# A change to a kernel

A Trainium2 kernel in raw Bass. Each change is traced through the code before it is run; then its result is given, and at the end why.

## The inputs

From the reference program:

~~~python
kernel_name = 'mk_pixart_seq_d4_seqx_r4_32abc5'
~~~

The reference program's inputs, by name, type and shape:

~~~text
x: float32 [16, 256, 256]
cond_1024: float32 [16, 256]
ctx_1024: float32 [16, 77, 256]
mask_BxS2_bf1: bool [16, 77]
mask_SxS_bk0: bool [256, 256]
L0_xcond_adaLN_W: float32 [256, 2304]
L0_xcond_adaLN_b: float32 [2304]
L0_xcond_norm1_w: float32 [256]
L0_xcond_qkv_W: float32 [256, 768]
L0_xcond_attn_out_W: float32 [256, 256]
L0_xcond_normc_w: float32 [256]
L0_xcond_cq_W: float32 [256, 256]
L0_xcond_ck_W: float32 [256, 256]
L0_xcond_cv_W: float32 [256, 256]
L0_xcond_co_W: float32 [256, 256]
L0_xcond_norm2_w: float32 [256]
L0_xcond_mlp_W1: float32 [256, 1024]
L0_xcond_mlp_b1: float32 [1024]
L0_xcond_mlp_W2: float32 [1024, 256]
L0_xcond_mlp_b2: float32 [256]
L1_xcond_Wq: float32 [256, 256]
L1_xcond_bq: float32 [256]
L1_xcond_Wkv: float32 [256, 512]
L1_xcond_bkv: float32 [512]
L1_xcond_Wp: float32 [256, 256]
L1_xcond_bp: float32 [256]
L1_xcond_Wss_q: float32 [256, 512]
L1_xcond_bss_q: float32 [512]
L1_xcond_Wss_kv: float32 [256, 512]
L1_xcond_bss_kv: float32 [512]
L2_xcond_W_mod: float32 [256, 1536]
L2_xcond_b_mod: float32 [1536]
L2_xcond_W_qkv: float32 [256, 768]
L2_xcond_b_qkv: float32 [768]
L2_xcond_W_proj: float32 [256, 256]
L2_xcond_b_proj: float32 [256]
L2_xcond_W_qc: float32 [256, 256]
L2_xcond_b_qc: float32 [256]
L2_xcond_W_kvc: float32 [256, 512]
L2_xcond_b_kvc: float32 [512]
L2_xcond_W_cproj: float32 [256, 256]
L2_xcond_b_cproj: float32 [256]
L2_xcond_W_mlp1: float32 [256, 1024]
L2_xcond_b_mlp1: float32 [1024]
L2_xcond_W_mlp2: float32 [1024, 256]
L2_xcond_b_mlp2: float32 [256]
L3_xcond_ln1_w: float32 [512, 256]
L3_xcond_ln1_b: float32 [512]
L3_xcond_ln2_w: float32 [512, 256]
L3_xcond_ln2_b: float32 [512]
L3_xcond_ln3_w: float32 [512, 256]
L3_xcond_ln3_b: float32 [512]
L3_xcond_qkv_w: float32 [768, 256]
L3_xcond_sa_out_w: float32 [256, 256]
L3_xcond_q_w: float32 [256, 256]
L3_xcond_k_w: float32 [256, 256]
L3_xcond_v_w: float32 [256, 256]
L3_xcond_ca_out_w: float32 [256, 256]
L3_xcond_ffn_w1: float32 [1024, 256]
L3_xcond_ffn_b1: float32 [1024]
L3_xcond_ffn_w2: float32 [256, 1024]
L3_xcond_ffn_b2: float32 [256]
~~~

## The kernel

This version passes the check below. Parts that the changes do not touch are left out, as marked.

~~~python
from contextlib import ExitStack
import concourse.bass as bass
from concourse import mybir
F32 = mybir.dt.float32
F32R = mybir.dt.float32r
BF16 = mybir.dt.bfloat16
U8 = mybir.dt.uint8
ALU = mybir.AluOpType
ACT = mybir.ActivationFunctionType
AX_X = mybir.AxisListType.X
P = 128
B, S, D = 16, 256, 256
H, HD = 16, 16
CTX = 77
CTXP = CTX + 1
FF = 4 * D
TC = S // P
FC = D // P
FFC = FF // P
PAIRS = H // 2
SCALE = HD ** -0.5
MASKED = 2.0 ** 120
VW = 32
VC = HD + 1
HG = P // VW
NG = H // HG
HALVES = 2
PER_HALF = NG // HALVES
SLOTS = 6
# ... lines 30 to 35 left out
QUERIES = 4
CROSS = 3
GATES = 2
OWN = 2
# ... lines 40 to 75 stand in the diff
HOP = {"pe": 0.29, "act": 0.21, "dve": 0.14, "pool": 0.12, "sp": 0.1}
TABLE = 1.28
ISSUE = {"ldw": 2.5, "zq": 0.63, "lh": 1.26, "ll": 0.63, "sd": 0.63}
TILES = {"S": "rows", "ST": "rows", "W": "columns"}
# ... lines 80 to 82 left out
    whole, mask, context = blk.whole, 1 if blk.mask else 0, not blk.whole and j == 1
# ... lines 84 to 114 left out
    def __init__(self, job, k, blk, name, j, eng, after, fill):
        self.job, self.li, self.seq, self.slot = job, job // B, job % B, job % SLOTS
        self.k, self.blk, self.name, self.j, self.eng, self.fill = k, blk, name, j, eng, fill
        self.after = [a for a in after if a is not None]
        self.before, self.cost = [], cost(blk, name, j)
        self.takes, self.gives = rings_of(blk, name, j)
        self.buf = self.n = None
        self.prior, self.got, self.times = {}, {}, {}
def rings_of(blk, name, j):
    takes, gives = (), ()
# ... lines 125 to 152 left out
    if name == "ldx":
        takes += ("x_in",)
# ... lines 155 to 160 stand in the diff
    if name == "W" and j == NG - 1:
        gives += ("own",) if blk.whole else ("cross",)
    if name == "pv":
        takes, gives = takes + ("back",), gives + ("gen",)
# ... lines 165 to 173 left out
class Program:
    def __init__(self):
        self.step, self.steps, self.ends, self.weights = {}, [], {}, {}
        for job in range(len(LAYERS) * B):
            self.job_steps(job)
        for st in self.steps:
            for a in st.after:
                a.before.append(st)
        for st in reversed(self.steps):
            st.rank = st.cost + HOP[st.eng] + max([b.rank for b in st.before if b.job == st.job], default=0.0)
        self.run()
    def add(self, job, k, blk, name, j, eng, after, fill=None):
        st = Step(job, k, blk, name, j, eng, after, fill)
        self.step[job, k, name, j] = st
# ... lines 188 to 208 stand in the diff
            ln = add("ln", 0, "dve", [last, left])
            nx = add("nx", 0, "dve", [add("rs", 0, "pool", [ln])])
            xT = add("xT", 0, "pe", [nx])
            xe = add("xe", 0, "act", [xT], xT)
            xb = add("xb", 0, "pool", [nx, ready, gate, None if k else kept]) if blk.out_bias else None
# ... lines 214 to 226 stand in the diff
            up = add("up", j, "pe", [xe, ready])
            ups.append(add("ge", j, "act", [up], up))
        for c in range(TC):
# ... lines 230 to 242 stand in the diff
            qkv = add("qkv", 1, "pe", [xe, ready, qkv])
            keys = high_and_low(1, qkv)
# ... lines 245 to 260 stand in the diff
        for u in range(blk.uses):
            rows = add("S", u, "pe", queries + keys)
# ... lines 263 to 280 left out
        for h in range(HALVES if blk.whole else 1):
            atT = add("atT", h, "pe", divided[h:h + 1] if blk.whole else divided)
            joined.append(add("ae", h, "act", [atT], atT))
        out = add("out", 0, "pe", joined)
# ... lines 285 to 295 stand in the diff
        table, now, events, left = None, 0.0, [], len(self.steps)
        for st in self.steps:
# ... lines 298 to 312 left out
            was, self.tiles = self.tiles, TILES.get(st.name, "whole")
# ... lines 314 to 324 left out
        while left:
            started = False
            for eng in ENGINES:
                if busy[eng] > now + 1e-9:
                    continue
# ... lines 330 to 336 stand in the diff
                if st.name in loads:
                    loads[st.name] += 1
# ... lines 339 to 384 left out
            for b in st.before:
                missing[b] -= 1
                if not missing[b]:
                    could[b.eng].append(b)
        self.length = now
# ... lines 390 to 400 stand in the diff
def column(n):
    return n % (PAIRS // FC) * FC + n // (PAIRS // FC)
def dit_stack(nc, a):
    plan = Program()
    step = plan.step
    keep = ExitStack()
    with keep:
        def sb(name, shape, dt=F32, stack=keep):
            return stack.enter_context(nc.sbuf_tensor(name, shape, dt))
        def sem(name):
            return keep.enter_context(nc.semaphore(name))
        def per_slot(name, shape, dt=F32):
            return [sb(f"{name}{s}", shape, dt) for s in range(SLOTS)]
# ... lines 414 to 416 left out
        gen = [keep.enter_context(nc.psum_tensor(f"gen{b}", [P, 512], F32)) for b in range(GEN)]
# ... lines 418 to 422 left out
        b_qk = sb("b_qk", [P, 6, FC])
# ... lines 424 to 429 left out
        x_dram = nc.dram_tensor("x_scratch", (B, S, D), F32, kind="Internal").ap()
# ... lines 431 to 453 left out
        adaln_loaded = {key: sem(f"adaln_loaded_{key}") for key in ("L0", "L1q", "L1kv", "L2", "L3a", "L3b", "L3c")}
# ... lines 455 to 467 left out
        with ExitStack() as pro:
# ... lines 469 to 471 left out
            ada = {"L0": sb("ada0", [P, FC, 9 * D], F32, pro), "L1q": sb("ada1q", [P, FC, 2 * D], F32, pro),
                   "L1kv": sb("ada1kv", [P, FC, 2 * D], F32, pro), "L2": sb("ada2", [P, FC, 6 * D], F32, pro),
                   "L3a": sb("ada3a", [P, FC, 2 * D], F32, pro), "L3b": sb("ada3b", [P, FC, 2 * D], F32, pro),
                   "L3c": sb("ada3c", [P, FC, 2 * D], F32, pro)}
# ... lines 476 to 479 left out
            gates = sb("gates", [B, N_GATE * D], F32, pro)
# ... lines 481 to 507 left out
            with nc.Block() as block:
# ... lines 509 to 591 left out
                def _(pe):
# ... lines 593 to 611 left out
                    for g, (key, col, silu) in enumerate(gate_src):
                        c = siluT if silu else condT
                        out = banks[g // 2][0:B, g % 2 * D:g % 2 * D + D]
                        for kc in range(FC):
                            pe.matmul(out, c[:, kc, :], ada[key][:, kc, col:col + D], start=kc == 0, stop=False)
# ... lines 617 to 625 stand in the diff
        x = per_slot("x", [P, TC, D])
        gate = [sb(f"gate{i}", [P, D]) for i in range(GATES)]
        xhat = per_slot("xhat", [P, TC, D])
# ... lines 629 to 639 stand in the diff
        rstd = per_slot("rstd", [P, TC])
        c_stats = per_slot("c_stats", [CTX, 6])
        c_mean_var = per_slot("c_mean_var", [CTX, 2])
        c_var_eps = per_slot("c_var_eps", [CTX, 1])
# ... lines 644 to 646 left out
        turned = [sb(f"turned{i}", [P, FC * S]) for i in range(TURNED)]
# ... lines 648 to 670 stand in the diff
        x_stored = slot_sems("x_stored")
        var_ready, rstd_ready, xhat_ready = (sem(n) for n in ("var_ready", "rstd_ready", "xhat_ready"))
        c_var_ready, c_rstd_ready, chat_ready = (sem(n) for n in ("c_var_ready", "c_rstd_ready", "chat_ready"))
        max_turned, hi_done, lo_done = (sem(n) for n in ("max_turned", "hi_done", "lo_done"))
        high_stored, low_stored, parts_placed = ([slot_sems(f"{n}{way}_") for way in range(3)]
# ... lines 676 to 679 left out
        rotated = sem("rotated")
        gen_full = [sem(f"gen_full{b}") for b in range(GEN)]
        gen_moved = [sem(f"gen_moved{b}") for b in range(GEN)]
        score_full = [sem(f"score_full{b}") for b in range(SCORES)]
        max_done = [sem(f"max_done{b}") for b in range(SCORES)]
# ... lines 685 to 707 stand in the diff
            return gen_full[fill.buf], fill.nf + 1
        def moved(fill):
            return gen_moved[fill.buf], fill.n + 1
        def score_filled(fill):
            return score_full[fill.buf], fill.nf + 1
# ... lines 713 to 719 stand in the diff
        def stored(job):
            st = plan.ends[job, "stx"]
# ... lines 722 to 728 left out
        def gate_of(st):
            return of(st, "ldg").got["gates"]
        def queries_of(st):
# ... lines 732 to 737 stand in the diff
            return rows_ready[st.j][st.slot], 16 * st.nth_part
        def width(st):
            return FC * CTXP if way(st) == 2 else FC * S
        def wait_parts(eng, st):
            eng.wait_ge(*stored_high(of(st, "ph", st.j)))
            eng.wait_ge(*stored_low(of(st, "pw", st.j)))
        def way(st):
            return st.j if st.blk.whole or st.j == 0 else 2
# ... lines 746 to 751 left out
        def stored_low(pw):
# ... lines 753 to 760 stand in the diff
            return key_columns(t) if way(st) == 2 else t[:, :].rearrange("p (c k) -> p c k", c=FC)
        with nc.Block() as block:
            @block.sync
            def _(sp):
                def load_x(st):
# ... lines 766 to 771 left out
                    if st.li:
                        sp.wait_ge(*stored(st.job - B))
                    src = x_dram if st.li else a["x"]
                    sp.dma_start(x_in[buf][:, :, :], src[st.seq].rearrange("(c p) d -> p c d", p=P)).then_inc(x_loaded[buf], 16)
                def load_context(st):
# ... lines 777 to 785 stand in the diff
                    sp.dma_start(gate[buf][:, :], src).then_inc(gate_loaded[buf], 16)
# ... lines 787 to 792 stand in the diff
# ... lines 793 to 822 left out
                def store_x(st):
                    s = st.slot
                    sp.wait_ge(*moved(ends_in(st.job)))
                    dst = a["out"] if st.li == len(LAYERS) - 1 else x_dram
                    sp.dma_start(dst[st.seq].rearrange("(c p) d -> p c d", p=P), x[s][:, :, :]).then_inc(x_stored[s], 16)
                def load_weights(st):
# ... lines 829 to 836 stand in the diff
                    elif st.name == "ldc":
# ... lines 838 to 854 left out
                for s in range(SLOTS):
                    sp.wait_ge(x_stored[s], 16 * len(range(s, len(LAYERS) * B, SLOTS)))
            @block.tensor
            def _(pe):
# ... lines 859 to 867 stand in the diff
# ... lines 868 to 876 left out
                def project(out, xT, weight, cols):
                    for fc in range(FC):
                        mm = pe.matmul(out, xT[:, fc], weight[:, fc, cols], start=fc == 0, stop=fc == FC - 1)
                    return mm
# ... lines 881 to 888 left out
                def transpose_context(st):
# ... lines 890 to 897 left out
                    mm.then_inc(gen_full[st.buf], 1)
                def project_in(st):
                    s, blk, j = st.slot, st.blk, st.j
                    context = not blk.whole and j > 0
                    pe.wait_ge(*moved(of(st, "cT" if context else "xT")))
# ... lines 903 to 919 stand in the diff
                        for t in range(2):
                            rows, first = slice(64 * t, 64 * t + 64), 64 - 64 * half
# ... lines 922 to 1000 left out
                def transpose_output(st):
# ... lines 1002 to 1009 left out
                    mm.then_inc(gen_full[st.buf], 1)
                def project_out(st):
                    s, blk = st.slot, st.blk
                    for h in range(HALVES if blk.whole else 1):
# ... lines 1014 to 1020 stand in the diff
                    pe.wait_ge(*moved(of(st, "xT")))
                    wait_weights(st)
                    buf = fill(st)
# ... lines 1024 to 1030 stand in the diff
                    for j in range(FFC // 2):
# ... lines 1032 to 1038 stand in the diff
                        transpose_tokens(st)
# ... lines 1040 to 1060 left out
            def _(act):
# ... lines 1062 to 1070 left out
                        act.wait_ge(weighed, before.nth_all)
# ... lines 1072 to 1081 stand in the diff
                for st in plan.order["act"]:
                    s, blk, j = st.slot, st.blk, st.j
                    if st.name == "xe":
# ... lines 1085 to 1088 left out
                        else:
                            ins = act.copy(xnT[s][:, :, :], buf[:, :].rearrange("p (f t) -> p f t", f=FC))
                        ins.then_inc(gen_moved[st.fill.buf], 1)
                    elif st.name == "ce":
# ... lines 1093 to 1101 stand in the diff
                        if blk.whole:
# ... lines 1103 to 1134 left out
                    elif st.name == "pv":
# ... lines 1136 to 1139 left out
                        act.copy(oT[st.buf][:, :, :], pv).then_inc(gen_moved[st.fill.buf], 1)
                    elif st.name == "ae":
                        act.wait_ge(*filled(st.fill))
                        chunks = chunks_of(blk, j)
# ... lines 1144 to 1152 stand in the diff
                        fn = ACT.Gelu_apprx_tanh if blk.gelu == "tanh" else ACT.Gelu
                        for i in range(2):
                            ins = act.activation(hT[:, 2 * j + i, :], gen[st.fill.buf][:, i * S:i * S + S], fn, bias=b1[:, 2 * j + i:2 * j + i + 1])
                        ins.then_inc(gen_moved[st.fill.buf], 1)
            @block.gpsimd
            def _(pool):
                n_gated, read = 0, None
                for st in plan.order["pool"]:
                    s, blk = st.slot, st.blk
                    if st.name == "rs":
                        pool.wait_ge(var_ready, of(st, "ln").nth_all)
                        pool.tensor_tensor(rstd[s][:, :], var_eps[s][:, :], minus_half[:, :], ALU.pow).then_inc(rstd_ready, 1)
                    elif st.name == "crs":
                        pool.wait_ge(c_var_ready, of(st, "cl").nth_all)
                        pool.tensor_tensor(c_rstd[s][:, :], c_var_eps[s][:, :], minus_half[0:CTX, 0:1], ALU.pow).then_inc(c_rstd_ready, 1)
                    elif st.name == "xb":
# ... lines 1169 to 1176 stand in the diff
                                pool.wait_ge(biased, read.nth_all)
                            n_gated, read = n_gated + 1, st
                            pool.tensor_tensor(gated_bias[:, :], add[:, :], gate[gate_of(st)][:, :], ALU.mult).then_inc(gated, 1)
# ... lines 1180 to 1183 left out
            def _(dve):
# ... lines 1185 to 1189 left out
                def statistics(st):
# ... lines 1191 to 1193 left out
                    else:
                        dve.wait_ge(*moved(x_step(st)))
                    for c in range(TC):
                        ins = dve.bn_stats(stats[s][:, c, :], src[:, c, :])
                    link(ins)
                    dve.memset(pause[:, :], 0.0)
# ... lines 1200 to 1206 stand in the diff
                    for c in range(TC):
                        ins = dve.tensor_scalar(xhat[s][:, c, :], src[:, c, :], mean_var[s][:, c, 0:1], rstd[s][:, c:c + 1],
                                                ALU.subtract, ALU.mult)
                    ins.then_inc(xhat_ready, 1)
                def context_statistics(st):
                    s, ctx = st.slot, of(st, "ldc")
                    dve.wait_ge(*loaded_context(ctx))
# ... lines 1214 to 1220 stand in the diff
                    dve.tensor_scalar(ctx[:, :], ctx[:, :], c_mean_var[s][:, 0:1], c_rstd[s][:, 0:1],
                                      ALU.subtract, ALU.mult).then_inc(chat_ready, 1)
                def turn(st):
# ... lines 1224 to 1236 left out
                    link(dve.tensor_tensor(other, other, table(st, sinT), ALU.mult))
# ... lines 1238 to 1248 stand in the diff
                    dve.wait_ge(hi_done, of(st, "hi", j).nth_all)
                    if st.blk.rope:
                        value = by_chunk(st, turned[of(st, "rt", j).got["turned"]])
                        dve.tensor_tensor(low, value, high, ALU.subtract).then_inc(lo_done, 1)
# ... lines 1253 to 1255 left out
                    if st.blk.qkv_bias:
                        for c in range(FC):
                            ins = dve.scalar_tensor_tensor(out=low[:, c, :], in0=bank[:, c, :], scalar=qk_bias_of(st)[:, c:c + 1],
                                                           in1=high[:, c, :], op0=ALU.add, op1=ALU.subtract)
                    else:
# ... lines 1261 to 1273 stand in the diff
                            dve.wait_ge(weighed, before.nth_all)
                        dve.tensor_tensor(v_cross[cross_of(st)][:, :, 0:HD], src, vb, ALU.add).then_inc(gen_moved[st.fill.buf], 1)
                        return
# ... lines 1277 to 1283 stand in the diff
                    ins.then_inc(gen_moved[st.fill.buf], 1)
# ... lines 1285 to 1369 left out
    def get(name):
        return np.ascontiguousarray(inputs[name])
# ... lines 1372 to 1389 left out
    mask = np.asarray(inputs["mask_SxS_bk0"])
# ... lines 1391 to 1423 left out
~~~

## The check

Each version is built for the chip and then run in the instruction-level simulator with its race detector on. The run must end, and the outputs must be finite and agree with the reference within bounds. A version can fail by a data race, a semaphore race, a deadlock, NaN or inf, wrong values, a read of memory that it has not written, or a refusal by the build. The simulator fills memory that was never written with NaN and refuses most reads of bytes that still belong to an earlier tile.

## Change 1, to the kernel above

~~~diff
--- before.py
+++ after.py
@@ -40,36 +40,30 @@
 MAXIMA = 3
 X_IN = 2
 CTX_IN = 2
+CTX_T = 3
 class Block:
-    def __init__(self, kind, mod=None, rope=False, mask=False, gate=None, qkv_bias=False, out_bias=False,
-                 ctx=None, ctx_mod=None, gelu=None):
-        self.kind, self.mod, self.rope, self.mask, self.gate = kind, mod, rope, mask, gate
-        self.qkv_bias, self.out_bias, self.ctx, self.ctx_mod, self.gelu = qkv_bias, out_bias, ctx, ctx_mod, gelu
+    def __init__(self, of, kind, area, eps, mod=None, rope=None, mask=False, gate=None, qk_bias=None, out_bias=False,
+                 ctx=None, ctx_mod=None, gelu=None, behind=None):
+        self.of, self.kind, self.area, self.eps, self.behind = of, kind, area, eps, behind
+        self.mod, self.rope, self.mask, self.gate = mod, rope, mask, gate
+        self.qk_bias, self.out_bias, self.ctx, self.ctx_mod, self.gelu = qk_bias, out_bias, ctx, ctx_mod, gelu
+        self.qkv_bias = qk_bias is not None
         self.whole = kind == "self"
         self.uses = PAIRS if self.whole else PAIRS // 2
         self.per_group = 2 if self.whole else 1
-class Layer:
-    def __init__(self, name, eps, rope_period, mod0, mods, gate0, gates, blocks):
-        self.name, self.eps, self.rope_period, self.blocks = name, eps, rope_period, blocks
-        self.mod0, self.mods, self.gate0, self.gates = mod0, mods, gate0, gates
-        self.kinds = [b.kind for b in blocks]
 LAYERS = [
-    Layer("L0", 1e-5, P, 0, 3, 0, 3, [
-        Block("self", mod=0, rope=True, mask=True, gate=0),
-        Block("cross", mod=1, gate=1, mask=True, ctx="raw"),
-        Block("mlp", mod=2, gate=2, out_bias=True, gelu="tanh")]),
-    Layer("L1", 1e-5, None, 3, 2, None, 0, [
-        Block("cross", mod=0, qkv_bias=True, out_bias=True, ctx="norm", ctx_mod=1)]),
-    Layer("L2", 1e-6, None, 5, 2, 3, 2, [
-        Block("self", mod=0, qkv_bias=True, out_bias=True, gate=0),
-        Block("cross", qkv_bias=True, out_bias=True, ctx="norm"),
-        Block("mlp", mod=1, gate=1, out_bias=True, gelu="tanh")]),
-    Layer("L3", 1e-5, S, 7, 3, None, 0, [
-        Block("self", mod=0, rope=True),
-        Block("cross", mod=1, rope=True, ctx="raw"),
-        Block("mlp", mod=2, out_bias=True, gelu="erf")]),
+    [Block("L0", "self", "A", 1e-5, mod=0, rope=P, mask=True, gate=0),
+     Block("L0", "cross", "B", 1e-5, mod=1, gate=1, mask=True, ctx="raw"),
+     Block("L0", "mlp", "M", 1e-5, mod=2, gate=2, out_bias=True, gelu="tanh")],
+    [Block("L1", "cross", "A", 1e-5, mod=3, qk_bias=0, out_bias=True, ctx="norm", ctx_mod=4)],
+    [Block("L2", "self", "B", 1e-6, mod=5, qk_bias=2, out_bias=True, gate=3),
+     Block("L2", "cross", "A", 1e-6, qk_bias=4, out_bias=True, ctx="norm"),
+     Block("L2", "mlp", "M", 1e-6, mod=6, gate=4, out_bias=True, gelu="tanh")],
+    [Block("L3", "self", "B", 1e-5, mod=7, rope=S),
+     Block("L3", "cross", "A", 1e-5, mod=8, rope=S, ctx="raw"),
+     Block("L3", "mlp", "M", 1e-5, mod=9, out_bias=True, gelu="erf")],
 ]
-KINDS = ["self", "cross", "mlp"]
+AREAS = ["A", "B", "M"]
 N_MOD = 10
 N_GATE = 5
 ENGINES = ("pe", "act", "dve", "pool", "sp")
@@ -155,6 +149,10 @@
     if name == "ldc":
         takes += ("ctx_in",)
     if name == "cT":
+        takes += ("ctxT",)
+    if name == "qkv" and j == 2 and not blk.whole:
+        gives += ("ctxT",)
+    if name == "cT":
         gives += ("ctx_in",)
     if name == "W" and j % PER_HALF == 0:
         takes += ("gen",)
@@ -188,21 +186,22 @@
         self.steps.append(st)
         return st
     def load_weights(self, li):
-        for k, blk in enumerate(LAYERS[li].blocks):
-            before = [i for i in range(li) if blk.kind in LAYERS[i].kinds]
-            users = [self.ends[before[-1] * B + seq, blk.kind] for seq in range(B)] if before else []
-            self.weights[li, blk.kind] = self.add(li * B, k, blk, "ldw", 0, "sp", users)
+        for k, blk in enumerate(LAYERS[li]):
+            before = blk.behind or max(((i, n) for i in range(li + 1) for n in range(len(LAYERS[i]))
+                                        if (i, n) < (li, k) and LAYERS[i][n].area == blk.area), default=None)
+            users = [self.ends[before[0] * B + seq, before[1]] for seq in range(B)] if before else []
+            self.weights[li, k] = self.add(li * B, k, blk, "ldw", 0, "sp", users)
     def job_steps(self, job):
         li, seq = job // B, job % B
-        layer, first = LAYERS[li], LAYERS[li].blocks[0]
+        layer, first = LAYERS[li], LAYERS[li][0]
         if seq == 0:
             self.load_weights(li)
         left = self.ends.get((job - SLOTS, "job"))
         kept = self.ends.get((job - SLOTS, "stx"))
-        last = self.add(job, 0, first, "ldx", 0, "sp", [self.ends.get((job - B, "stx"))])
+        last = early = self.add(job, 0, first, "ldx", 0, "sp", [self.ends.get((job - B, "stx"))])
         gate_free = left
-        for k, blk in enumerate(layer.blocks):
-            ready = self.weights[li, blk.kind]
+        for k, blk in enumerate(layer):
+            ready = self.weights[li, k]
             def add(name, j, eng, after, fill=None):
                 return self.add(job, k, blk, name, j, eng, after, fill)
             gate = add("ldg", 0, "sp", [gate_free]) if blk.gate is not None else None
@@ -214,13 +213,14 @@
             if blk.kind == "mlp":
                 last = self.mlp_steps(add, xe, xb, ready)
             else:
-                last = self.attention_steps(add, blk, job, xe, [xb, gate, None if k else kept], ready)
-            self.ends[job, blk.kind] = last
+                last = self.attention_steps(add, blk, job, xe, [xb, gate, None if k else kept], ready, early)
+            self.ends[job, k] = last
+            early = xe
             gate_free = last if gate else gate_free
             if k == 0:
                 (xb or last).gives += ("x_in",)
         self.ends[job, "job"] = last
-        self.ends[job, "stx"] = self.add(job, len(layer.blocks) - 1, blk, "stx", 0, "sp", [last])
+        self.ends[job, "stx"] = self.add(job, len(layer) - 1, blk, "stx", 0, "sp", [last])
     def mlp_steps(self, add, xe, xb, ready):
         ups, last = [], None
         for j in range(FFC // 2):
@@ -230,13 +230,18 @@
             down = add("down", c, "pe", ups)
             last = add("res", c, "dve", [down, xb, last], down)
         return last
-    def attention_steps(self, add, blk, job, xe, ready_x, ready):
+    def attention_steps(self, add, blk, job, xe, ready_x, ready, early):
         def high_and_low(j, fill):
             value = add("rt", j, "dve", [fill], fill) if blk.rope else None
             high = add("hi", j, "act", [value or fill])
             low = add("lo", j, "dve", [high], None if blk.rope else fill)
             none = add("zq", j, "sp", [xe]) if j == 0 else None
-            return [add("lh", j, "sp", [add("ph", j, "act", [high]), none]), add("ll", j, "sp", [add("pw", j, "sp", [low]), none])]
+            before = () if blk.whole or j == 0 else self.ends.get((slot, "context"), ())
+            loads = [add("lh", j, "sp", [add("ph", j, "act", [high, *before]), none]), add("ll", j, "sp", [add("pw", j, "sp", [low, *before]), none])]
+            if not blk.whole and j:
+                self.ends[slot, "context"] = loads
+            return loads
+        slot = f"slot{job % SLOTS}"
         if blk.whole:
             qkv = add("qkv", 0, "pe", [xe, ready])
             queries = high_and_low(0, qkv)
@@ -245,16 +250,15 @@
             qkv = add("qkv", 2, "pe", [xe, ready, qkv])
             value = add("ve", 2, "dve" if blk.qkv_bias else "act", [qkv], qkv)
         else:
-            before = self.ends.get((job - SLOTS, "qkv2"))
-            ctx = add("ldc", 0, "sp", [])
+            ctx = add("ldc", 0, "sp", [early])
             if blk.ctx == "norm":
                 cl = add("cl", 0, "dve", [ctx])
                 ctx = add("cn", 0, "dve", [add("crs", 0, "pool", [cl])])
-            cT = add("cT", 0, "pe", [ctx, ready, before])
+            cT = add("cT", 0, "pe", [ctx, ready])
             ce = add("ce", 0, "act", [cT], cT)
             qkv = add("qkv", 1, "pe", [ce, ready])
             keys = high_and_low(1, qkv)
-            qkv = self.ends[job, "qkv2"] = add("qkv", 2, "pe", [ce, ready, qkv])
+            qkv = add("qkv", 2, "pe", [ce, ready, qkv])
             value = add("ve", 2, "dve" if blk.qkv_bias else "act", [qkv], qkv)
             queries = high_and_low(0, add("qkv", 0, "pe", [xe, ready]))
         n, maxima, exps = blk.uses // HALVES, [], []
@@ -285,11 +289,11 @@
         return add("res", 0, "dve", [out] + ready_x, out)
     def run(self):
         rings = {"gen": GEN, "score": SCORES, "back": BACKS, "hid": 1, "parts": PARTS, "turned": TURNED, "own": OWN,
-                 "max": MAXIMA, "queries": QUERIES, "cross": CROSS, "gates": GATES, "x_in": X_IN, "ctx_in": CTX_IN}
+                 "max": MAXIMA, "queries": QUERIES, "cross": CROSS, "gates": GATES, "x_in": X_IN, "ctx_in": CTX_IN, "ctxT": CTX_T}
         empty = {ring: [(b, None) for b in range(n)] for ring, n in rings.items()}
         probs, held, taken, signals, emptied, given = [(b, None) for b in range(PROBS)], {}, {}, {}, {}, {}
         owner, issued, halves = None, 0, []
-        busy, loads = {eng: 0.0 for eng in ENGINES}, {"ldx": 0, "ldc": 0}
+        busy, loads = {eng: 0.0 for eng in ENGINES}, {"ldx": 0}
         could = {eng: [] for eng in ENGINES}
         missing = {st: len(st.after) for st in self.steps}
         self.order, self.tiles = {eng: [] for eng in ENGINES}, "whole"
@@ -330,7 +334,7 @@
                 can = [st for st in could[eng] if startable(st)]
                 if not can:
                     continue
-                st = min(can, key=lambda st: (9 * st.job - st.rank - 2 * (eng == "pe" and TILES.get(st.name, "whole") == self.tiles), 0))
+                st = min(can, key=lambda st: (12 * st.job - st.rank - 4 * (eng == "pe" and TILES.get(st.name, "whole") == self.tiles), 0))
                 could[eng].remove(st)
                 self.order[eng].append(st)
                 started = True
@@ -390,11 +394,11 @@
         for order in self.order.values():
             seen = {}
             for st in order:
-                for key in ((st.name, st.slot, st.j), (st.name, st.slot), st.name, (st.name, "rope", st.blk.rope),
+                for key in ((st.name, st.slot, st.j), (st.name, st.slot), st.name, (st.name, "rope", bool(st.blk.rope)),
                             (st.name, st.slot, "way", st.j, st.blk.whole or st.j == 0)):
                     seen[key] = seen.get(key, 0) + 1
                 st.nth_part, st.nth, st.nth_all = seen[st.name, st.slot, st.j], seen[st.name, st.slot], seen[st.name]
-                st.nth_rope = seen[st.name, "rope", st.blk.rope]
+                st.nth_rope = seen[st.name, "rope", bool(st.blk.rope)]
                 st.nth_way = seen[st.name, st.slot, "way", st.j, st.blk.whole or st.j == 0]
 def chunks_of(blk, h):
     return [h] if blk.whole else list(range(FC))
@@ -617,9 +621,9 @@
                         mm = pe.matmul(out, ones16[:, :], gate_bias[:, g * D:g * D + D], start=False, stop=True)
                         if g % 2 or g == N_GATE - 1:
                             mm.then_inc(gate_sum_done, 1)
-        w = {"qkv": sb("w_qkv", [P, FC, 3 * D]), "so": sb("w_so", [P, FC, D]), "cq": sb("w_cq", [P, FC, D]),
-             "ckv": sb("w_ckv", [P, FC, 2 * D]), "co": sb("w_co", [P, FC, D]),
-             "w1": sb("w_w1", [P, FC, FF]), "w2": sb("w_w2", [P, FFC, D])}
+        shapes = {"q": [P, FC, D], "kv": [P, FC, 2 * D], "out": [P, FC, D], "w1": [P, FC, FF], "w2": [P, FFC, D]}
+        w = {area: {part: sb(f"w_{part}{area}", shapes[part]) for part in (("w1", "w2") if area == "M" else ("q", "kv", "out"))}
+             for area in AREAS}
         bias = {key: sb(f"b_{key}", [P, D]) for key in ("qkv", "so", "ckv", "co", "b2")}
         b1 = sb("b_b1", [P, FFC])
         x_in = [sb(f"x_in{i}", [P, TC, D]) for i in range(X_IN)]
@@ -629,11 +633,11 @@
         xnT = per_slot("xnT", [P, FC, S])
         at, delta, atT = xhat, xhat, xnT
         ctx_in = [sb(f"ctx_in{i}", [CTX, D]) for i in range(CTX_IN)]
-        ctxT = per_slot("ctxT", [P, FC, CTX])
+        ctxT = [sb(f"ctxT{i}", [P, FC, CTX]) for i in range(CTX_T)]
         q_stack = [sb(f"q_stack{i}", [P, PAIRS, S], F32R) for i in range(QUERIES)]
         maxT = [sb(f"maxT{i}", [4 * PAIRS, TC, P], F32R) for i in range(MAXIMA)]
         row_max = per_slot("row_max", [P, TC, H])
-        rsum = per_slot("rsum", [P, TC, H])
+        rsum = row_max
         stats = per_slot("stats", [P, TC, 6])
         mean_var = per_slot("mean_var", [P, TC, 2])
         var_eps = per_slot("var_eps", [P, TC])
@@ -648,23 +652,19 @@
         hT = sb("hT", [P, FFC, S])
         oT = [sb(f"oT{i}", [P, PER_HALF, S]) for i in range(BACKS)]
         probs = [sb(f"probs{b}", [P, 4, S]) for b in range(PROBS)]
-        weight_loads = [
-            {"qkv": ["L0_qkv"], "so": ["L0_so"], "cq": ["L0_cq"], "ckv": ["L0_ck", "L0_cv"], "co": ["L0_co"],
-             "w1": ["L0_w1"], "w2": ["L0_w2"]},
-            {"cq": ["L1_cq"], "ckv": ["L1_ckv"], "co": ["L1_co"]},
-            {"qkv": ["L2_qkv"], "so": ["L2_so"], "cq": ["L2_cq"], "ckv": ["L2_ckv"], "co": ["L2_co"],
-             "w1": ["L2_w1"], "w2": ["L2_w2"]},
-            {"qkv": ["L3_qkv"], "so": ["L3_so"], "cq": ["L3_cq"], "ckv": ["L3_ck", "L3_cv"], "co": ["L3_co"],
-             "w1": ["L3_w1"], "w2": ["L3_w2"]}]
-        bias_loads = [
-            {"b2": "L0_b2", "b1": "L0_b1"},
-            {"ckv": "L1_bkv", "co": "L1_bo"},
-            {"qkv": "L2_bqkv", "so": "L2_bso", "ckv": "L2_bkv", "co": "L2_bo", "b2": "L2_b2", "b1": "L2_b1"},
-            {"b2": "L3_b2", "b1": "L3_b1"}]
-        block_of = {"qkv": "self", "so": "self", "cq": "cross", "ckv": "cross", "co": "cross", "w1": "mlp", "w2": "mlp",
-                    "b2": "mlp", "b1": "mlp"}
-        out_bias = {"self": "so", "cross": "co", "mlp": "b2"}
-        w_loaded = {kind: sem(f"w_loaded_{kind}") for kind in KINDS}
+        weight_loads = {("L0", "self"): ["L0_qkv", "L0_so"], ("L0", "cross"): ["L0_cq", "L0_ck", "L0_cv", "L0_co"],
+                        ("L0", "mlp"): ["L0_w1", "L0_w2"],
+                        ("L1", "cross"): ["L1_cq", "L1_ckv", "L1_co"],
+                        ("L2", "self"): ["L2_qkv", "L2_so"], ("L2", "cross"): ["L2_cq", "L2_ckv", "L2_co"],
+                        ("L2", "mlp"): ["L2_w1", "L2_w2"],
+                        ("L3", "self"): ["L3_qkv", "L3_so"], ("L3", "cross"): ["L3_cq", "L3_ck", "L3_cv", "L3_co"],
+                        ("L3", "mlp"): ["L3_w1", "L3_w2"]}
+        bias_loads = {("L0", "mlp"): {"b2": "L0_b2", "b1": "L0_b1"},
+                      ("L1", "cross"): {"ckv": "L1_bkv", "co": "L1_bo"},
+                      ("L2", "self"): {"qkv": "L2_bqkv", "so": "L2_bso"}, ("L2", "cross"): {"ckv": "L2_bkv", "co": "L2_bo"},
+                      ("L2", "mlp"): {"b2": "L2_b2", "b1": "L2_b1"},
+                      ("L3", "mlp"): {"b2": "L3_b2", "b1": "L3_b1"}}
+        w_loaded = {area: sem(f"w_loaded_{area}") for area in AREAS}
         x_loaded = [sem(f"x_loaded{i}") for i in range(X_IN)]
         ctx_loaded = [sem(f"ctx_loaded{i}") for i in range(CTX_IN)]
         gate_loaded = [sem(f"gate_loaded{i}") for i in range(GATES)]
@@ -685,23 +685,38 @@
         exp_done = [sem(f"exp_done{b}") for b in range(SCORES)]
         weighed = sem("weighed")
         dve_link = sem("dve_link")
-        def weight_dmas(li, kind):
-            out = []
-            for key, names in weight_loads[li].items():
-                if block_of[key] == kind:
-                    width = w[key].shape[2] // len(names)
-                    for i, name in enumerate(names):
-                        out.append((w[key][:, :, i * width:(i + 1) * width], a[name].rearrange("(c p) n -> p c n", p=P)))
-            for key, name in bias_loads[li].items():
-                if block_of[key] == kind:
-                    if key == "b1":
-                        out.append((b1[:, :], a[name]))
-                    else:
-                        n = a[name].shape[0]
-                        out.append((bias[key][:, :], a[name][n - D:n].partition_broadcast(P)))
-            return out
-        loads_through = {kind: [16 * sum(len(weight_dmas(j, kind)) for j in range(li + 1)) for li in range(len(LAYERS))]
-                         for kind in KINDS}
+        def weight_dmas(blk):
+            out, tiles = [], w[blk.area]
+            names = weight_loads[blk.of, blk.kind]
+            wide = [a[name].rearrange("(c p) n -> p c n", p=P) for name in names]
+            if blk.kind == "mlp":
+                out += [(tiles["w1"], wide[0]), (tiles["w2"], wide[1])]
+            elif blk.whole:
+                out += [(tiles["q"], wide[0][:, :, 0:D]), (tiles["kv"], wide[0][:, :, D:3 * D]), (tiles["out"], wide[1])]
+            else:
+                out.append((tiles["q"], wide[0]))
+                width = 2 * D // (len(names) - 2)
+                for i, src in enumerate(wide[1:-1]):
+                    out.append((tiles["kv"][:, :, i * width:(i + 1) * width], src))
+                out.append((tiles["out"], wide[-1]))
+            for key, name in bias_loads.get((blk.of, blk.kind), {}).items():
+                if key == "b1":
+                    out.append((b1, a[name]))
+                else:
+                    n = a[name].shape[0]
+                    out.append((bias_tile(blk, key), a[name][n - D:n].partition_broadcast(P)))
+            return [(dst[:, :] if len(dst.shape) == 2 else dst[:, :, :], src) for dst, src in out]
+        def bias_tile(blk, key):
+            return bias[key]
+        def out_bias_of(blk):
+            return bias_tile(blk, {"self": "so", "cross": "co", "mlp": "b2"}[blk.kind])
+        counted, loads_through = dict.fromkeys(AREAS, 0), {}
+        for blocks in LAYERS:
+            for blk in blocks:
+                counted[blk.area] += 16 * len(weight_dmas(blk))
+                loads_through[blk] = counted[blk.area]
+        def weights_loaded(blk):
+            return w_loaded[blk.area], loads_through[blk]
         def of(st, name, j=0):
             return step[st.job, st.k, name, j]
         def filled(fill):
@@ -713,7 +728,7 @@
         def x_of(st):
             return x_in[of(st, "ldx").got["x_in"]] if st.k == 0 else x[st.slot]
         def x_step(st):
-            blk = LAYERS[st.li].blocks[st.k - 1]
+            blk = LAYERS[st.li][st.k - 1]
             return step[st.job, st.k - 1, "down", TC - 1] if blk.kind == "mlp" else step[st.job, st.k - 1, "out", 0]
         def ends_in(job):
             return plan.ends[job, "job"].fill
@@ -732,6 +747,8 @@
             return q_stack[of(st, "zq").got["queries"]]
         def cross_of(st):
             return of(st, "qkv", 1).got["cross"]
+        def context_of(st):
+            return of(st, "cT").got["ctxT"]
         def own(st):
             return of(st, "qkv", 1).got["own"]
         def rows_placed(st):
@@ -753,8 +770,10 @@
             return low_stored[way(pw)][pw.slot], 16 * pw.nth_way
         def placed(low):
             return parts_placed[way(low)][low.slot], 16 * (3 if low.j else 4) * low.nth_way
+        def placed_before(st):
+            return parts_placed[2][st.slot], 16 * 3 * (st.nth_way - 1)
         def qk_bias_of(st):
-            return b_qk[:, (0 if st.li == 1 else 2 if st.blk.whole else 4) + st.j, :]
+            return b_qk[:, st.blk.qk_bias + st.j, :]
         def key_columns(t):
             return t[:, 0:FC * CTXP].rearrange("p (c k) -> p c k", c=FC)[:, :, 0:CTX]
         def by_chunk(st, t):
@@ -777,9 +796,11 @@
                     buf, freed = st.got["ctx_in"], st.prior["ctx_in"]
                     if freed is not None:
                         sp.wait_ge(*filled(freed))
+                    if st.k:
+                        sp.wait_ge(*moved(step[st.job, st.k - 1, "xT", 0]))
                     sp.dma_start(ctx_in[buf][:, :], a["ctx"][st.seq]).then_inc(ctx_loaded[buf], 16)
                 def load_gate(st):
-                    buf, at_col = st.got["gates"], (LAYERS[st.li].gate0 + st.blk.gate) * D
+                    buf, at_col = st.got["gates"], st.blk.gate * D
                     if st.prior["gates"] is not None:
                         sp.wait_ge(*moved(st.prior["gates"].fill))
                     src = gates_dram[st.seq, at_col:at_col + D].partition_broadcast(P)
@@ -787,6 +808,8 @@
                 def store_low(st):
                     n = width(st)
                     sp.wait_ge(*lo_finished(of(st, "lo", st.j)))
+                    if way(st) == 2 and st.nth_way > 1:
+                        sp.wait_ge(*placed_before(st))
                     sp.dma_start(parts_dram[st.slot, way(st), :, 1, 0:n], parts_of(st).bitcast(F32)[:, 1, 0:n]).then_inc(low_stored[way(st)][st.slot], 16)
                 def rows_of(st):
                     stack = (lambda: queries_of(st), lambda: k_self[own(st)], lambda: k_cross[cross_of(st)])[way(st)]()
@@ -829,8 +852,8 @@
                     if st.after:
                         done = max(st.after, key=lambda res: res.nth_all)
                         sp.wait_ge(*moved(done.fill))
-                    for dst, src in weight_dmas(st.li, st.blk.kind):
-                        sp.dma_start(dst, src).then_inc(w_loaded[st.blk.kind], 16)
+                    for dst, src in weight_dmas(st.blk):
+                        sp.dma_start(dst, src).then_inc(w_loaded[st.blk.area], 16)
                 for st in plan.order["sp"]:
                     if st.name == "ldx":
                         load_x(st)
@@ -859,9 +882,9 @@
                 pe.wait_ge(init_done, 1)
                 loaded = {}
                 def wait_weights(st):
-                    if loaded.get(st.blk.kind) != st.li:
-                        loaded[st.blk.kind] = st.li
-                        pe.wait_ge(w_loaded[st.blk.kind], loads_through[st.blk.kind][st.li])
+                    if loaded.get(st.blk.area) != st.blk:
+                        loaded[st.blk.area] = st.blk
+                        pe.wait_ge(*weights_loaded(st.blk))
                 def fill(st):
                     if st.n:
                         pe.wait_ge(gen_moved[st.buf], st.n)
@@ -903,17 +926,16 @@
                     wait_weights(st)
                     buf = fill(st)
                     if j < 2:
-                        weight, at_col = (w["qkv"], j * D) if blk.whole else (w["ckv"], 0) if context else (w["cq"], 0)
-                        xT, out = ctxT[s] if context else xnT[s], by_chunk(st, buf)
+                        weight, xT, out = w[blk.area]["kv" if j else "q"], ctxT[context_of(st)] if context else xnT[s], by_chunk(st, buf)
                         for c in range(FC):
-                            cols = slice(at_col + c * P, at_col + c * P + P)
+                            cols = slice(c * P, c * P + P)
                             for fc in range(FC):
                                 mm = pe.matmul(out[:, c, :], weight[:, fc, cols], xT[:, fc, :], start=fc == 0, stop=fc == FC - 1)
                     elif context:
-                        mm = project(buf[0:CTX, 0:D], ctxT[s], w["ckv"], slice(D, 2 * D))
+                        mm = project(buf[0:CTX, 0:D], ctxT[context_of(st)], w[blk.area]["kv"], slice(D, 2 * D))
                     else:
                         for c in range(TC):
-                            mm = project(buf[:, c * D:c * D + D], xnT[s][:, :, c * P:c * P + P], w["qkv"], slice(2 * D, 3 * D))
+                            mm = project(buf[:, c * D:c * D + D], xnT[s][:, :, c * P:c * P + P], w[blk.area]["kv"], slice(D, 2 * D))
                     mm.then_inc(gen_full[st.buf], 1)
                 def add_mask(buf, mask):
                     for half in range(2):
@@ -1014,7 +1036,7 @@
                         pe.wait_ge(*moved(of(st, "atT", h)))
                     buf = fill(st)
                     for c in range(TC):
-                        mm = project(buf[:, c * D:c * D + D], atT[s][:, :, c * P:c * P + P], w["so" if blk.whole else "co"], slice(0, D))
+                        mm = project(buf[:, c * D:c * D + D], atT[s][:, :, c * P:c * P + P], w[blk.area]["out"], slice(0, D))
                     mm.then_inc(gen_full[st.buf], 1)
                 def mlp_up(st):
                     s, j = st.slot, st.j
@@ -1024,7 +1046,7 @@
                     for i in range(2):
                         col = (2 * j + i) * P
                         for fc in range(FC):
-                            mm = pe.matmul(buf[:, i * S:i * S + S], w["w1"][:, fc, col:col + P], xnT[s][:, fc, :],
+                            mm = pe.matmul(buf[:, i * S:i * S + S], w["M"]["w1"][:, fc, col:col + P], xnT[s][:, fc, :],
                                            start=fc == 0, stop=fc == FC - 1)
                     mm.then_inc(gen_full[st.buf], 1)
                 def mlp_down(st):
@@ -1032,7 +1054,7 @@
                         pe.wait_ge(*moved(of(st, "up", j)))
                     buf, c = fill(st), st.j
                     for j in range(FFC):
-                        mm = pe.matmul(buf[:, 0:D], hT[:, j, c * P:c * P + P], w["w2"][:, j, :], start=j == 0, stop=j == FFC - 1)
+                        mm = pe.matmul(buf[:, 0:D], hT[:, j, c * P:c * P + P], w["M"]["w2"][:, j, :], start=j == 0, stop=j == FFC - 1)
                     mm.then_inc(gen_full[st.buf], 1)
                 for st in plan.order["pe"]:
                     if st.name == "xT":
@@ -1072,10 +1094,12 @@
                 def store_high(st):
                     n = width(st)
                     act.wait_ge(hi_done, of(st, "hi", st.j).nth_all)
+                    if way(st) == 2 and st.nth_way > 1:
+                        act.wait_ge(*placed_before(st))
                     act.dma_start(parts_dram[st.slot, way(st), :, 0, 0:n], parts_of(st).bitcast(F32)[:, 0, 0:n]).then_inc(high_stored[way(st)][st.slot], 16)
                 def modulated(st, out, buf, pair, width, stride):
                     for fc in range(FC):
-                        col = (LAYERS[st.li].mod0 + pair) * 2 * FC + fc
+                        col = pair * 2 * FC + fc
                         ins = act.activation(out[:, fc, :], buf[:, fc * stride:fc * stride + width], ACT.Identity,
                                              bias=mod_all[:, st.seq, col + FC:col + FC + 1], scale=mod_all[:, st.seq, col:col + 1])
                     return ins
@@ -1093,9 +1117,9 @@
                         act.wait_ge(*filled(st.fill))
                         buf = gen[st.fill.buf]
                         if blk.ctx_mod is not None:
-                            ins = modulated(st, ctxT[s], buf, blk.ctx_mod, CTX, P)
+                            ins = modulated(st, ctxT[context_of(st)], buf, blk.ctx_mod, CTX, P)
                         else:
-                            ins = act.copy(ctxT[s][:, :, :], buf[:, 0:FC * P].rearrange("p (f t) -> p f t", f=FC)[:, :, 0:CTX])
+                            ins = act.copy(ctxT[context_of(st)][:, :, :], buf[:, 0:FC * P].rearrange("p (f t) -> p f t", f=FC)[:, :, 0:CTX])
                         ins.then_inc(gen_moved[st.fill.buf], 1)
                     elif st.name == "ve":
                         act.wait_ge(*filled(st.fill))
@@ -1144,9 +1168,9 @@
                         src = gen[st.fill.buf][:, 0:len(chunks) * S].rearrange("p (f t) -> p f t", t=S)
                         act.copy(atT[s][:, chunks[0]:chunks[-1] + 1, :], src).then_inc(gen_moved[st.fill.buf], 1)
                     elif st.name == "ge":
-                        if loaded[0] != st.li:
-                            loaded[0] = st.li
-                            act.wait_ge(w_loaded["mlp"], loads_through["mlp"][st.li])
+                        if loaded[0] != blk:
+                            loaded[0] = blk
+                            act.wait_ge(*weights_loaded(blk))
                         if st.prior.get("hid") is not None:
                             act.wait_ge(*filled(st.prior["hid"]))
                         act.wait_ge(*filled(st.fill))
@@ -1169,8 +1193,8 @@
                         pool.wait_ge(xhat_ready, of(st, "nx").nth_all)
                         if st.k == 0 and st.job >= SLOTS:
                             pool.wait_ge(*stored(st.job - SLOTS))
-                        pool.wait_ge(w_loaded[blk.kind], loads_through[blk.kind][st.li])
-                        add = bias[out_bias[blk.kind]]
+                        pool.wait_ge(*weights_loaded(blk))
+                        add = out_bias_of(blk)
                         if blk.gate is not None:
                             pool.wait_ge(*loaded_gate(st))
                             if read is not None:
@@ -1200,7 +1224,7 @@
                     for c in range(TC):
                         ins = dve.bn_aggr(mean_var[s][:, c, :], stats[s][:, c, :])
                     link(ins)
-                    dve.tensor_scalar(var_eps[s][:, :], mean_var[s][:, :, 1], LAYERS[st.li].eps, None, ALU.add).then_inc(var_ready, 1)
+                    dve.tensor_scalar(var_eps[s][:, :], mean_var[s][:, :, 1], st.blk.eps, None, ALU.add).then_inc(var_ready, 1)
                 def normalise(st):
                     s, src = st.slot, x_of(st)
                     dve.wait_ge(rstd_ready, of(st, "rs").nth_all)
@@ -1214,7 +1238,7 @@
                     link(dve.bn_stats(c_stats[s][:, :], ctx_in[ctx.got["ctx_in"]][:, :]))
                     dve.memset(pause[:, :], 0.0)
                     link(dve.bn_aggr(c_mean_var[s][:, :], c_stats[s][:, :]))
-                    dve.tensor_scalar(c_var_eps[s][:, :], c_mean_var[s][:, 1:2], LAYERS[st.li].eps, None, ALU.add).then_inc(c_var_ready, 1)
+                    dve.tensor_scalar(c_var_eps[s][:, :], c_mean_var[s][:, 1:2], st.blk.eps, None, ALU.add).then_inc(c_var_ready, 1)
                 def context_normalise(st):
                     s, ctx = st.slot, ctx_in[of(st, "ldc").got["ctx_in"]]
                     dve.wait_ge(c_rstd_ready, of(st, "crs").nth_all)
@@ -1238,11 +1262,11 @@
                     dve.wait_ge(*moved(fill))
                     dve.tensor_tensor(value, value, other, ALU.add).then_inc(rotated, 1)
                 def by_period(st, t):
-                    return key_columns(t) if way(st) == 2 else t[:, :].rearrange("p (r k) -> p r k", k=LAYERS[st.li].rope_period)
+                    return key_columns(t) if way(st) == 2 else t[:, :].rearrange("p (r k) -> p r k", k=st.blk.rope)
                 def table(st, t):
                     if way(st) == 2:
                         return t[:, 0:CTX].unsqueeze(1).to_broadcast([P, FC, CTX])
-                    period = LAYERS[st.li].rope_period
+                    period = st.blk.rope
                     return t[:, 0:period].unsqueeze(1).to_broadcast([P, FC * S // period, period])
                 def low_part(st):
                     s, j, high, low = st.slot, st.j, by_chunk(st, parts_of(st)[:, 0, :]).bitcast(F32), by_chunk(st, parts_of(st)[:, 1, :])
@@ -1261,13 +1285,13 @@
                         ins = dve.tensor_tensor(low, bank, high, ALU.subtract)
                     ins.then_inc(gen_moved[st.fill.buf], 1)
                 def wait_bias(st):
-                    dve.wait_ge(w_loaded[st.blk.kind], loads_through[st.blk.kind][st.li])
+                    dve.wait_ge(*weights_loaded(st.blk))
                 def values(st):
                     s = st.slot
                     dve.wait_ge(*filled(st.fill))
                     wait_bias(st)
                     if not st.blk.whole:
-                        vb = bias["ckv"][0:CTX, :].rearrange("p (h d) -> p h d", d=HD)
+                        vb = bias_tile(st.blk, "ckv")[0:CTX, :].rearrange("p (h d) -> p h d", d=HD)
                         src = gen[st.fill.buf][0:CTX, 0:D].rearrange("p (h d) -> p h d", d=HD)
                         before = of(st, "qkv", 1).prior["cross"]
                         if before is not None:
@@ -1277,7 +1301,7 @@
                     before = of(st, "qkv", 1).prior["own"]
                     if before is not None:
                         dve.wait_ge(weighed, before.nth_all)
-                    vb = bias["qkv"][:, :].rearrange("p (h d) -> p h d", d=HD)
+                    vb = bias_tile(st.blk, "qkv")[:, :].rearrange("p (h d) -> p h d", d=HD)
                     for c in range(TC):
                         src = gen[st.fill.buf][:, c * D:c * D + D].rearrange("p (h d) -> p h d", d=HD)
                         ins = dve.tensor_tensor(v_self[own(st)][:, c, :, 0:HD], src, vb, ALU.add)
~~~

### Trace

1. Hunks in order.
 - Constants and `Block`/`LAYERS`: each block now carries `of`, `area`, `eps`, absolute `mod`, `gate` and `qk_bias`, and `rope` as a period. `CTX_T = 3` is new.
 - `rings_of`: new ring `ctxT`, taken by `cT` and given by the cross block's `qkv` 2.
 - `load_weights`, `job_steps`: areas A, B, M replace kinds; `ends` is keyed by (job, k); `early` is new.
 - `attention_steps`: `ph`/`pw` of the context keys depend on the slot's earlier context loads; `ldc` depends on `early`; `before` on `qkv2` is removed.
 - `run`: ring added, `ldc` leaves `loads`, priority weights change, rope counts use `bool`.
 - Tiles: `w` by area, `ctxT` 3 buffers, `rsum = row_max`.
 - Weight DMAs, bias tiles, `w_loaded` and `loads_through` are rebuilt.
 - Engines: `context_of`, `placed_before`, context wait on `xT`, weight operands, eps and period lookups.

2. Are the table values preserved? Old mod0 of 0, 3, 5, 7 gives L1 pair 3 and context pair 4, L2 pairs 5 and 6, L3 pairs 7, 8 and 9; the new entries match. Old `gate0` 3 in L2 gives 3 and 4; new 3 and 4. Old `qk_bias_of` bases 0, 2, 4 equal the new `qk_bias`, and base 4 + j 1 = 5 is inside `b_qk`'s 6. Epsilons (1e-6 only in L2), masks and output biases match. Rope periods P and S match. `bool(st.blk.rope)` keeps one count across P and S, so the single `rotated` semaphore is still counted over all roped steps.

3. Does each projection read the right columns? Self: `q` gets 0:256 of the 768-wide source and `kv` gets 256:768. K used columns 256:512, now `kv` 0:256; V used 512:768, now `kv` 256:512 through `slice(D, 2 * D)`. Cross L0 has four names, so width = 512//2 = 256 and ck and cv land at 0 and 256. L1 has three names, so width is 512 and one DMA fills it. `out` replaces `so` and `co`. The DMA shapes agree: [128, 2, n] for attention, [128, 2, 1024] and [128, 8, 256] for the MLP. Biases are 2-D and take the `len(dst.shape) == 2` branch. All stay SBUF operands with the same dtype.

4. Can a load overwrite an area in use? The area A sequence is L0 self, L1 cross, L2 cross, L3 cross; B is L0 cross, L2 self, L3 self. For L1, k 0, the greatest earlier (i, n) in A is (0, 0), and `self.ends[seq, 0]` holds the last `res` of all 16 L0 self blocks. SP waits `moved(done.fill)` for the `res` with the greatest `nth_all`. The Trainium skill's VectorE page notes that a held instruction waits for every earlier one, while the PSUM page calls the queue strict FIFO. Each `res` consumes `out`, the last read of that area's weights, so the closing semaphore follows these reads.

5. The biases are still shared by key, not by area; does that break? `qkv` and `so` are loaded only for L2 self. `ckv` and `co` are loaded for L1 cross, then L2 cross, both in A, with L2's load behind every L1 cross `res`. `b2` and `b1` live with M. `xb` reads an output bias before `res`, which depends on it. No bias tile is replaced early.

6. Are the weight counts right? A: L0 self is 3 DMAs, 48. L1 cross is 3 weights + 2 biases, reaching 128. L2 cross adds 5, reaching 208. L3 cross adds 4, reaching 272. Each load waits for its predecessor's users, so the order on `w_loaded["A"]` is the counted one. `loaded.get(st.blk.area) != st.blk` waits once per block, and blocks of one area do not interleave on PE because the next load follows all users.

7. Is `ctxT` protected with three buffers? `ce` writes `ctxT[context_of(st)]` on ACT after `filled(st.fill)`, the fill made by `cT` on PE. The ring lets `cT` start only after `qkv` 2 of the previous holder gave the buffer. Both are on PE. The Trainium skill's TensorE page says matmuls start and complete in program order, so `cT`'s increment implies that the old reads ended. The writer `ce` precedes `qkv` 1 and 2 of the same block through the unchanged `moved(of(st, "cT"))`.

8. Removing the `qkv2` edge also removes an order over `parts_dram[slot, 2]`. What replaces it? The second context use on a slot has `nth_way` 2, and `ph` and `pw` both wait for `16 * 3 * 1 = 48`; the third waits for 96. `placed` counts 16 * 3 per use for j nonzero, so 48 means that the previous three reads have landed in full. Could increments of use n satisfy the wait early? `lh` follows `ph` and `ll` follows `pw`, each already behind 48*(n-1), so the threshold is met by older DMAs only. The plan edge `*before` to `lh` and `ll` gives the same order, so neither queue waits on something planned behind it.

9. Is the moved `ldc` wait sound? For k > 0, SP waits `moved(step[st.job, st.k - 1, "xT", 0])`, which `xe` increments, and `early = xe` puts that step first in the plan. For L1, k 0, `early` is `ldx`, also on SP.

10. Can the rings lock now that `ldc` has no job order? L1 jobs 16 and 17 may hold both `ctx_in` buffers, waiting for area A. Both then hold both `x_in` buffers too, so every L0 job has finished block 0, which is exactly what area A needs. If only job 16 is ahead, one `ctx_in` circulates for the L0 crosses. In L3, job 48 cannot reach `xe` before area B loads, which needs every L2 self finished, so job 47's `ldc` is eligible long before. For L2 against L1, job 33's `ldx` needs an `x_in` that job 31 or 32 frees; while job 31 lacks its context it keeps one, and job 33 waits for all of job 32's self block. Job 31's `ldc` is waiting throughout, so a lock would need the freed buffer to miss it. The remaining choice logic is left out, but no cycle follows from the printed edges.

11. Does `rsum = row_max` destroy a live maximum? Row maxima feed `maxT`, whose [32, 2, 128] shape fits all heads, and the exponentials depend on it; the sums come after `W` and `pv`. A conflict would need half 1's maxima to be read after half 0's sums are written to the same columns. The lines that turn the maxima and write the sums are left out, so the column overlap cannot be checked. The next block's maxima follow `divided`, `atT`, `out` and `res`, so a later overwrite is ordered.

12. Space: old attention weights are 6144 + 2048 + 2048 + 4096 + 2048 = 16384 bytes per partition; new are 2 * 8192 = 16384. `ctxT` loses 3 * 616 and `rsum` 6 * 128 bytes. Usage shrinks.

13. Every renamed read has a matching producer and every shortened lifetime has a wait. The riskiest printed access is the reuse of `parts_dram` way 2, closed by `sp.wait_ge(*placed_before(st))` and its ACT twin. The row-maximum alias is the residual risk. The forecast is a pass, with a race on `row_max` or a ring lock as the alternatives.

Verdict before the run: it passes the check (chance of passing: 82 in 100).

### Result

The version passed the check. It also gave the right result on a Trainium2 chip.

## Why change 1 passed

A near version failed with a data race:

~~~text
RaceCondition: Single-core race (core 0)
WRITE(parts1) without proper synchronization with prior op READ(parts1) that updates low_stored0_0 to 224, but this WRITE only waited on low_stored0_0 >= 208. The prior op is SDMA packets on HWDGE queue of SP (qSPDynamicHW) engines 0,1,2,3,4,5,6,7,8,9,10,11,12,13,14,15 (#1162 on engine 0).
Prior Instruction I-2595 :  SP DMACopy wait:S[lo_done]>=1 out=[dt.float32@parts_scratch_set+512:[[1024, 128], [1, 512]]] in=[dt.float32@parts1_set+512:[[1024, 128], [1, 512]]] queue=qSPDynamicHW mode=Copy oob_is_err=True cce_op=AluOpType.bypass single_packet=False ant_dge_precooked=True  update:S[low_stored0_0]+=16
[cut]
~~~

From that version to this one (the hunks that bear on the fault; 5 others are left out):

~~~diff
--- before.py
+++ after.py
@@ -390,9 +395,9 @@
             seen = {}
             for st in order:
-                for key in ((st.name, st.slot, st.j), (st.name, st.slot), st.name, (st.name, "rope", st.blk.rope),
+                for key in ((st.name, st.slot, st.j), (st.name, st.slot), st.name, (st.name, "rope", bool(st.blk.rope)),
                             (st.name, st.slot, "way", st.j, st.blk.whole or st.j == 0)):
                     seen[key] = seen.get(key, 0) + 1
                 st.nth_part, st.nth, st.nth_all = seen[st.name, st.slot, st.j], seen[st.name, st.slot], seen[st.name]
-                st.nth_rope = seen[st.name, "rope", st.blk.rope]
+                st.nth_rope = seen[st.name, "rope", bool(st.blk.rope)]
                 st.nth_way = seen[st.name, st.slot, "way", st.j, st.blk.whole or st.j == 0]
 def chunks_of(blk, h):
~~~

The near version broke in the count behind `lo_done`. `rope` used to be `True`; it now holds a period, P for L0 and S for L3. The roped branch of `low_part` raises one `lo_done` for both. Under the key `(st.name, "rope", st.blk.rope)` the count restarts at 1 in L3. `bool(st.blk.rope)` keeps one count over both periods.

The near version has the raw key, and its message fits exactly: the store waits `S[lo_done]>=1` yet raises `low_stored0_0` to 224, the 14th way-0 store on slot 0. Slot 0 makes six such stores in L0 (jobs 0, 6, 12, two blocks each), three in L1 (18, 24, 30) and four in L2 (36, 42). The 14th is therefore job 48, the first L3 block. L0 had long since passed 1, so the store could read `parts1` before its own low part was written. The racing WRITE, which waited only for 208, is likely that `lo`: its entry is cut, and `lo_finished` is left out.

The deciding rule comes from the code: a wait's number must count every increment of its semaphore up to the one it waits for. The message shows it broken. The `placed_before` waits guard DRAM way 2, while the message names `parts1` and way 0.

The trace in hindsight. Step 2 decided it: it saw that `bool` keeps one count across P and S, but it named `rotated`; the message shows `lo_done`, so the closing reason was only half reached, and step 13 put the main risk on `parts_dram` way 2 instead.

Step 10 is false thrice. "job 48 cannot reach `xe` before area B loads": `xe` follows `xT`, `nx`, `rs`, `ln`, none of which takes `ready`. "while job 31 lacks its context it keeps one" and "job 33 waits for all of job 32's self block": both blocks have `out_bias`, so `xb` gives `x_in`, needing neither context nor the block's end.

The opening of step 8 is unsupported: the removed edge put `cT` behind the earlier job's `qkv` 2, and no printed edge puts that `qkv` 2 behind the loads that read `parts_dram`.

Steps 8, 10 and 11 leaned on left-out lines. The pass settles the ring-lock and `row_max` doubts for this build.

To carry over. When a flag that keys a wait count becomes a many-valued setting, check that the key still groups every step that increments the one semaphore waited on, here `lo_done`.
